# A change to a kernel

A Trainium2 kernel in Tile for eight cores. Each change is traced through the code before it is run; then its result is given, and at the end why.

## The inputs

From the reference program:

~~~python
kernel_name = 'mk_conv_seq_d2_conv_nchw128_84f03d'
~~~

The reference program's inputs, by name, type and shape, before any split over the cores:

~~~text
x: bfloat16 [4, 128, 64, 64]
L0_conv_norm_w: bfloat16 [128]
L0_conv_norm_b: bfloat16 [128]
L0_conv_qkv_w: bfloat16 [384, 128]
L0_conv_qkv_b: bfloat16 [384]
L0_conv_proj_w: bfloat16 [128, 128]
L0_conv_proj_b: bfloat16 [128]
L1_conv_w1: bfloat16 [128, 128, 3, 3]
L1_conv_alpha1: bfloat16 [1]
L1_conv_gamma1: bfloat16 [128]
L1_conv_beta1: bfloat16 [128]
L1_conv_w2: bfloat16 [128, 128, 3, 3]
L1_conv_alpha2: bfloat16 [1]
L1_conv_gamma2: bfloat16 [128]
L1_conv_beta2: bfloat16 [128]
~~~

## The kernel

This version passes the check below.

~~~python
import contextlib
import numpy as np
import concourse.bass as bass
from concourse import mybir
from concourse.kernels.custom_comms.operand import get_peer_info
from concourse.libnrt import PhysicalAddress, logical_to_physical_core_id
F32 = mybir.dt.float32
BF16 = mybir.dt.bfloat16
ACTF = mybir.ActivationFunctionType
ALU = mybir.AluOpType
NCHUNK = 4
CH = 512
NKB = 32
DV = 3072
EPS = 1e-5
SC = 32.0 ** -0.5
SAFE = 33.5
KIF = 22
GROUPS8 = [list(range(8))]
def input_shard_spec():
    return {"x": (("core_a", "core_b"), None, None, None)}
def _consts(nc):
    p = np.arange(128)
    ident = np.eye(128, dtype=np.float32)
    grp = (p[:, None] // 16 == p[None, :] // 16).astype(np.float32) / 16.0
    sel = np.zeros((128, 3), np.float32)
    for r in range(8):
        sel[2 * r, 0] = -0.125
        sel[2 * r + 1, 1] = 0.125
        sel[2 * r, 2] = 0.125
    head = (p[:, None] // 32 == np.arange(4)[None, :]).astype(np.float32)
    allc = np.concatenate([ident, grp, sel, head], axis=1)
    return nc.inline_tensor(allc, name="const_pack")
def kernel(tc, ins, outs):
    nc = tc.nc
    x = ins["x"]
    out = outs[0]
    V, S, T, G = nc.vector, nc.scalar, nc.tensor, nc.gpsimd
    const_d = _consts(nc)
    mk_d = nc.inline_tensor(np.tile(np.array([[0.0, 1.0], [1.0, 0.0]], np.float32)[:, None, :], (1, 128, 1)), name="mk_tab")
    pid = nc.sync.partition_id()
    half_sp = pid % 2
    with (
        tc.sbuf_pool(name="persist", bufs=1) as pp,
        tc.sbuf_pool(name="work", bufs=2) as wp,
        tc.sbuf_pool(name="pexp", bufs=5) as ep,
        tc.psum_pool(name="ps", bufs=1) as ps,
    ):
        PE, POOL = mybir.EngineType.PE, mybir.EngineType.Pool
        xt = pp.tile([128, 4096], BF16, name="xt")
        xo = pp.tile([128, 2048], BF16, name="xo")
        xf = x[0].rearrange("c h w -> c (h w)")
        cpk = pp.tile([128, 263], F32, name="cpk")
        wqkv = pp.tile([128, 3, 128], BF16, name="wqkv")
        wproj = pp.tile([128, 128], BF16, name="wproj")
        vr = pp.tile([16, 128], BF16, name="vr")
        alr = pp.tile([1, 2], BF16, name="alr")
        mk = pp.tile([128, 2], F32, name="mk")
        w1r = pp.tile([128, 1152], BF16, name="w1r")
        w2r = pp.tile([128, 1152], BF16, name="w2r")
        def row(r, ap, eng=nc.gpsimd):
            eng.dma_start(out=vr[r : r + 1, :], in_=ap.rearrange("(o c) -> o c", o=1))
        for i in range(4):
            nc.sync.dma_start(out=xt[:, i * 1024 : (i + 1) * 1024], in_=xf[:, i * 1024 : (i + 1) * 1024])
        nc.sync.dma_start(out=cpk[:], in_=const_d[:, :])
        nc.sync.dma_start(out=wqkv[:], in_=ins["L0_conv_qkv_w"].rearrange("(t o) c -> o t c", t=3))
        row(0, ins["L0_conv_norm_w"])
        row(1, ins["L0_conv_norm_b"])
        nc.gpsimd.dma_start(out=vr[2:5, :], in_=ins["L0_conv_qkv_b"].rearrange("(t c) -> t c", t=3))
        xs = x[0, :, bass.ds(half_sp * 32, 32), :].rearrange("c h w -> c (h w)")
        nc.sync.dma_start(out=xo[:], in_=xs)
        row(5, ins["L0_conv_proj_b"])
        row(6, ins["L1_conv_gamma1"])
        row(7, ins["L1_conv_beta1"])
        row(8, ins["L1_conv_gamma2"])
        row(9, ins["L1_conv_beta2"])
        nc.gpsimd.dma_start(out=alr[:, 0:1], in_=ins["L1_conv_alpha1"].rearrange("(a o) -> a o", o=1))
        nc.gpsimd.dma_start(out=alr[:, 1:2], in_=ins["L1_conv_alpha2"].rearrange("(a o) -> a o", o=1))
        nc.sync.dma_start(out=wproj[:], in_=ins["L0_conv_proj_w"][:, :])
        nc.sync.dma_start(out=w1r[:], in_=ins["L1_conv_w1"].rearrange("o i a b -> o (i a b)"))
        nc.sync.dma_start(out=w2r[:], in_=ins["L1_conv_w2"].rearrange("o i a b -> o (i a b)"))
        nc.sync.dma_start(out=mk[:], in_=mk_d[bass.ds(half_sp, 1), :, :].rearrange("a p f -> (a p) f"))
        pidv = nc.vector.partition_id()
        partner = (pidv // 2) * 2 + (1 - pidv % 2)
        identf = cpk[:, 0:128]
        grpf = cpk[:, 128:256]
        sel = cpk[0:16, 256:259]
        warm = pp.tile([1, 2], F32, name="warm")
        V.memset(warm[:], 0.0)
        S.preload_act_table_set("natural_log_exp_and_others")
        S.activation(out=warm[:, 1:2], in_=warm[:, 0:1], func=ACTF.Exp)
        ones = pp.tile([128, 32], BF16, name="ones")
        V.memset(ones[:], 1.0)
        onesr = pp.tile([1, 128], BF16, name="onesr")
        V.memset(onesr[:], 1.0)
        wdat = pp.tile([128, 512], BF16, name="wdat")
        V.memset(wdat[:], 0.0)
        grp_one = pp.tile([4, 1], F32, name="grp_one")
        V.memset(grp_one[:], 1.0)
        headb = pp.tile([128, 4], BF16, name="headb")
        ident = pp.tile([128, 128], BF16, name="ident")
        S.copy(out=ident[:], in_=identf)
        V.tensor_copy(out=headb[:], in_=cpk[:, 259:263])
        def psa(nm="sa"):
            return ps.tile([128, 2048], F32, name=nm, tag="sa")
        def psb(nm="sb"):
            return ps.tile([128, 1024], F32, name=nm, tag="sb")
        def misc(nm="misc"):
            return ps.tile([128, 512], F32, name=nm, tag="misc")
        st = pp.tile([128, 6, 6], F32, name="st")
        mea = pp.tile([128, 2], F32, name="mea")
        meb = pp.tile([128, 2], F32, name="meb")
        junk = pp.tile([128, 1024], BF16, name="junk")
        for i, s0 in enumerate((0, 512, 1024, 2560, 3072, 3584)):
            V.bn_stats(out=st[:, i, :], in_=xt[:, s0 : s0 + 512])
        S.activation(out=junk[:], in_=xt[:, 1536:2560], func=ACTF.Copy, scale=1.0 / 4096.0, accum_out=meb[:, 0:1])
        S.activation(out=junk[:], in_=xt[:, 1536:2560], func=ACTF.Square, scale=1.0 / 64.0, accum_out=meb[:, 1:2])
        V.bn_aggr(out=mea[:], in_=st[:].rearrange("p a b -> p (a b)"))
        V.scalar_tensor_tensor(out=mea[:, 1:2], in0=mea[:, 0:1], scalar=mea[:, 0:1], in1=mea[:, 1:2], op0=ALU.mult, op1=ALU.add)
        me = pp.tile([128, 2], F32, name="me")
        V.scalar_tensor_tensor(out=me[:], in0=mea[:], scalar=DV / 4096.0, in1=meb[:], op0=ALU.mult, op1=ALU.add)
        wU = pp.tile([128, 384], BF16, name="wU")
        wS = pp.tile([128, 384], BF16, name="wS")
        wpT = pp.tile([128, 128], BF16, name="wpT")
        vf = pp.tile([128, 10], F32, name="vf")
        alf = pp.tile([128, 2], F32, name="alf")
        kT = [pp.tile([128, 4096], BF16, name=f"kT{p}") for p in range(2)]
        qT = [pp.tile([128, 2048], BF16, name=f"qT{p}") for p in range(2)]
        va = pp.tile([128, NKB, 128], BF16, name="va")
        qbias = pp.tile([128, 1], F32, name="qbias")
        gs = pp.tile([128, 2], F32, name="gs")
        gBb = pp.tile([128, 1], BF16, name="gBb")
        xpad = pp.tile([128, 68, 66], BF16, name="xpad")
        h1 = pp.tile([128, 34, 66], BF16, name="h1")
        cw = [pp.tile([128, 9, 128], BF16, name=f"cw{j}") for j in range(2)]
        qbs = [pp.tile([128, 1152], BF16, name=f"wqb{j}") for j in range(2)]
        qfs = [pp.tile([128, 1152], F32, name=f"wq{j}") for j in range(2)]
        pb = pp.tile([128, 1], F32, name="pb")
        bnp = pp.tile([128, 2, 4], F32, name="bnp")
        bst = [pp.tile([128, 6, 6], F32, name=f"bst{j}") for j in range(2)]
        y1 = [pp.tile([128, 512], F32, name=f"y1_{j}") for j in range(3)]
        ye = pp.tile([128, 256], F32, name="ye")
        halo_s = pp.tile([128, 256], BF16, name="halo_s")
        halo_r = pp.tile([128, 8, 256], BF16, name="halo_r")
        pieces = ((0, 256), (256, 512), (512, 1024), (1024, 1536), (1536, 2048))
        gat = [pp.tile([128, 8, q1 - q0], BF16, name=f"gat{k}") for k, (q0, q1) in enumerate(pieces)]
        def rsqrt(dst, src):
            S.activation(out=dst, in_=src, func=ACTF.Ln)
            S.activation(out=dst, in_=dst, func=ACTF.Exp, scale=-0.5)
        region = contextlib.ExitStack()
        region.enter_context(tc.manual_schedule(engines={PE, POOL}))
        if True:
            def keep_warm(bank, n, w=512):
                for _ in range(n):
                    T.matmul(bank[:, 0:w], lhsT=wdat[:, 0:128], rhs=wdat[:, 0:w], start=True, stop=True)
            wb = psa("warmup")
            keep_warm(wb, 20)
            mt = ps.tile([128, 1024], BF16, name="mt", tag="misc")
            for t in range(3):
                T.transpose(mt[:, t * 128 : (t + 1) * 128], wqkv[:, t, :], ident[:])
            S.copy(out=wU[:], in_=mt[:, 0:384])
            mv5 = ps.tile([128, 1024], BF16, name="mv5", tag="sb")
            T.transpose(mv5[:, 0:5], vr[0:5, :], ident[0:5, 0:5])
            V.tensor_copy(out=vf[:, 0:5], in_=mv5[:, 0:5])
            gst = ps.tile([128, 512], F32, name="gst", tag="acc")
            T.matmul(gst[:, 0:2], lhsT=grpf, rhs=me[:], start=True, stop=True)
            keep_warm(wb, 7)
            V.tensor_copy(out=gs[:], in_=gst[:, 0:2])
            nvg = pp.tile([128, 6], F32, name="nvg")
            V.scalar_tensor_tensor(out=nvg[:, 0:1], in0=gs[:, 0:1], scalar=gs[:, 0:1], in1=gs[:, 1:2], op0=ALU.mult, op1=ALU.subtract)
            V.tensor_scalar(out=nvg[:, 1:2], in0=nvg[:, 0:1], scalar1=-1.0, scalar2=0.0, op0=ALU.mult, op1=ALU.max)
            V.tensor_scalar_add(out=nvg[:, 2:3], in0=nvg[:, 1:2], scalar1=EPS)
            rsqrt(nvg[:, 3:4], nvg[:, 2:3])
            V.tensor_scalar_mul(out=nvg[:, 4:5], in0=nvg[:, 3:4], scalar1=vf[:, 0:1])
            V.tensor_scalar_mul(out=wS[:, 128:256], in0=wU[:, 128:256], scalar1=nvg[:, 4:5])
            V.tensor_scalar_mul(out=wS[:, 0:128], in0=wU[:, 0:128], scalar1=nvg[:, 4:5])
            V.scalar_tensor_tensor(out=nvg[:, 0:1], in0=gs[:, 0:1], scalar=nvg[:, 4:5], in1=vf[:, 1:2], op0=ALU.mult, op1=ALU.subtract)
            V.tensor_scalar_mul(out=gBb[:], in0=nvg[:, 0:1], scalar1=-1.0)
            V.tensor_scalar_mul(out=wS[:, 256:384], in0=wU[:, 256:384], scalar1=nvg[:, 4:5])
            flat = [t_[:].rearrange("p a b -> p (a b)") for t_ in gat]
            sqk, pslow, ptr, sqq = flat[4], flat[3], flat[2], flat[1]
            G.memset(xpad[:, 0:36, :], 0.0)
            G.memset(h1[:], 0.0)
            def even_odd(t_, i, o, n=2):
                return t_[:, i * 512 : (i + 1) * 512].rearrange("p (a o k) -> p a o k", a=2, o=2)[:, :, o, :]
            def square(dst, src, i):
                cols = slice(i * 512, (i + 1) * 512)
                G.tensor_mul(out=dst[:, cols], in0=src[:, cols], in1=src[:, cols])
            flag = pp.tile([1, 1], mybir.dt.int32, name="flag")
            def guard():
                m = misc()
                for b in range(48):
                    src = sqk[:, b * 128 : (b + 1) * 128] if b < 32 else sqq[:, (b - 32) * 128 : (b - 31) * 128]
                    T.matmul(m[:, 4 * b : 4 * b + 4], lhsT=src, rhs=headb[:], start=True, stop=True)
                    if b % 16 == 15:
                        yield
                mxn = pp.tile([128, 8], F32, name="mxn")
                V.tensor_reduce(out=mxn[:, 0:4], in_=m[:, 0:128].rearrange("p (b h) -> p h b", h=4), axis=mybir.AxisListType.X, op=ALU.max)
                V.tensor_reduce(out=mxn[:, 4:8], in_=m[:, 128:192].rearrange("p (b h) -> p h b", h=4), axis=mybir.AxisListType.X, op=ALU.max)
                yield "evac"
                m = misc()
                for j in range(2):
                    T.transpose(m[0:4, j * 128 : (j + 1) * 128], mxn[:, 4 * j : 4 * j + 4], identf)
                kq = pp.tile([4, 4], F32, name="kq")
                V.tensor_reduce(out=kq[:, 0:2], in_=m[0:4, 0:256].rearrange("p (j t) -> p j t", j=2), axis=mybir.AxisListType.X, op=ALU.max)
                V.tensor_mul(out=kq[:, 2:3], in0=kq[:, 0:1], in1=kq[:, 1:2])
                V.tensor_scalar(out=kq[:, 3:4], in0=kq[:, 2:3], scalar1=(SAFE / SC) ** 2, scalar2=0.0, op0=ALU.is_le, op1=ALU.add)
                yield "evac"
                m = misc()
                T.matmul(m[0:1, 0:1], lhsT=kq[:, 3:4], rhs=grp_one[:], start=True, stop=True)
                V.tensor_scalar(out=flag[:], in0=m[0:1, 0:1], scalar1=3.5, scalar2=0.0, op0=ALU.is_ge, op1=ALU.add)
                yield "evac"
            def make_k(i):
                m = misc()
                T.matmul(m[:], lhsT=wS[:, 128:256], rhs=xt[:, i * 512 : (i + 1) * 512], start=True, stop=True)
                V.tensor_copy(out=kT[0][:, i * 512 : (i + 1) * 512], in_=m[:])
                V.tensor_copy(out=even_odd(kT[1][64:128], i, 1), in_=even_odd(kT[0][0:64], i, 1))
                V.tensor_copy(out=even_odd(kT[1][0:64], i, 0), in_=even_odd(kT[0][64:128], i, 0))
                square(sqk, kT[0], i)
                yield
            def make_q(i, tile=None):
                m = misc() if tile is None else tile
                cols = slice(i * 512, (i + 1) * 512)
                T.matmul(m[:, 0:512], lhsT=wS[:, 0:128], rhs=xo[:, cols], start=True, stop=True)
                V.tensor_scalar_add(out=qT[0][:, cols], in0=m[:, 0:512], scalar1=qbias[:])
                V.tensor_copy(out=qT[1][64:128, cols], in_=qT[0][0:64, cols])
                V.tensor_copy(out=qT[1][0:64, cols], in_=qT[0][64:128, cols])
                square(sqq, qT[0], i)
                yield
            def make_v(i):
                m = misc()
                for j in range(4):
                    kb = 4 * i + j
                    T.matmul(m[:, j * 128 : (j + 1) * 128], lhsT=xt[:, kb * 128 : (kb + 1) * 128], rhs=wS[:, 256:384], start=True, stop=True)
                V.tensor_copy(out=va[:, 4 * i : 4 * i + 4, :], in_=m[:].rearrange("p (a b) -> p a b", a=4))
                yield
            def quant():
                m = misc()
                T.matmul(m[:, 0:2], lhsT=onesr[:], rhs=alr[:], start=True, stop=True)
                V.tensor_copy(out=alf[:], in_=m[:, 0:2])
                V.reciprocal(out=bnp[:, :, 0], in_=alf[:])
                neg = pp.tile([128, 2], F32, name="neg")
                V.tensor_scalar_mul(out=neg[:], in0=bnp[:, :, 0], scalar1=-1.0)
                V.tensor_max(out=neg[:], in0=neg[:], in1=bnp[:, :, 0])
                V.tensor_mul(out=bnp[:, :, 1], in0=neg[:], in1=alf[:])
                V.tensor_mul(out=neg[:], in0=neg[:], in1=neg[:])
                V.tensor_scalar_mul(out=bnp[:, :, 2], in0=neg[:], scalar1=64.0 * EPS)
                for j in range(2):
                    wr = (w1r, w2r)[j]
                    q = qfs[j]
                    E = G
                    E.tensor_scalar(out=q[:], in0=wr[:], scalar1=bnp[:, j, 0:1], scalar2=3.0, op0=ALU.mult, op1=ALU.min)
                    E.tensor_scalar(out=q[:], in0=q[:], scalar1=-4.0, scalar2=3072.0, op0=ALU.max, op1=ALU.add)
                    E.tensor_scalar(out=q[:], in0=q[:], scalar1=-3072.0, scalar2=12582912.0, op0=ALU.add, op1=ALU.add)
                    E.tensor_scalar(out=qbs[j][:], in0=q[:], scalar1=-12582912.0, scalar2=0.0, op0=ALU.add, op1=ALU.add)
                yield "evac"
            def params():
                m = ps.tile([128, 1024], BF16, name="mt", tag="misc")
                T.transpose(m[:, 0:128], wproj[:], ident[:])
                T.transpose(m[:, 128:138], vr[0:10, :], ident[0:10, 0:10])
                V.tensor_copy(out=wpT[:], in_=m[:, 0:128])
                V.tensor_copy(out=vf[:, 5:10], in_=m[:, 133:138])
                yield "evac"
                m = misc()
                T.matmul(m[:, 0:1], lhsT=wU[:, 256:384], rhs=gBb[:], start=True, stop=True)
                vb = pp.tile([128, 1], BF16, name="vb")
                V.tensor_add(out=vb[:], in0=m[:, 0:1], in1=vf[:, 4:5])
                yield "evac"
                m = misc()
                T.matmul(m[:, 0:1], lhsT=wpT[:], rhs=vb[:], start=True, stop=True)
                V.tensor_add(out=pb[:], in0=m[:, 0:1], in1=vf[:, 5:6])
                for j in range(2):
                    V.scalar_tensor_tensor(out=bnp[:, j, 3:4], in0=bnp[:, j, 1:2], scalar=8.0, in1=vf[:, 6 + 2 * j : 7 + 2 * j], op0=ALU.mult, op1=ALU.mult)
                yield
            def conv_tr(j, taps):
                m = ps.tile([128, 1024], BF16, name="mt", tag="misc")
                for n, t in enumerate(taps):
                    T.transpose(m[:, n * 128 : (n + 1) * 128], qbs[j][:].rearrange("p (i t) -> p i t", t=9)[:, :, t], ident[:])
                V.tensor_copy(out=cw[j][:, taps[0] : taps[-1] + 1, :], in_=m[:, 0 : len(taps) * 128].rearrange("p (a b) -> p a b", b=128))
                yield "evac" if len(taps) < 3 else None
            def conv_taps(dst, j, src, r0, nr):
                for t in range(9):
                    kh, kw = t // 3, t % 3
                    T.matmul(dst, lhsT=cw[j][:, t, :], rhs=src[:, r0 + kh : r0 + kh + nr, kw : kw + 64], start=(t == 0), stop=(t == 8))
                    yield
            def conv1_piece(c):
                r0, nr, k = {0: (1, 6, 0), 1: (7, 8, 1), 3: (25, 6, 2)}[c]
                m = misc()
                yield from conv_taps(m[:, 0 : nr * 64], 0, xpad, r0 + 1, nr)
                V.bn_stats(out=bst[0][:, k, :], in_=m[:, 0 : nr * 64])
                V.tensor_copy(out=y1[k][:, 0 : nr * 64], in_=m[:, 0 : nr * 64])
            def halo():
                G.tensor_copy(out=halo_s[:, 0:128].rearrange("p (a b) -> p a b", a=2), in_=xpad[:, 2:4, 1:65])
                G.tensor_copy(out=halo_s[:, 128:256].rearrange("p (a b) -> p a b", a=2), in_=xpad[:, 32:34, 1:65])
                with tc.collective(replica_groups=GROUPS8, shared_outs=[halo_r[:]], sems=1) as cc:
                    (recv,) = cc.sems
                    inc = cc.remote_dma_broadcast_einops(halo_r[:], halo_s[:], remote_sem=recv, repeat="R p f -> S p R f")
                    cc.wait_inc(recv, inc, acquire=[halo_r[:]])
                for r0, q0, k in ((0, 128, 0), (34, 0, 1)):
                    V.tensor_scalar_mul(
                        out=xpad[:, r0 : r0 + 2, 1:65],
                        in0=halo_r[:, bass.ds(partner, 1), q0 : q0 + 128].rearrange("p o (a b) -> p (o a) b", a=2),
                        scalar1=mk[:, k : k + 1],
                    )
                yield "evac"
            def edge_rows():
                m = misc()
                for t in range(9):
                    kh, kw = t // 3, t % 3
                    T.matmul(m[:, 0:256], lhsT=cw[0][:, t, :], rhs=xpad[:, kh : kh + 64, :].rearrange("p (e a) b -> p e a b", e=2)[:, :, 0:2, kw : kw + 64], start=(t == 0), stop=(t == 8))
                    yield
                V.bn_stats(out=bst[0][:, 3, :], in_=m[:, 64:192])
                V.tensor_copy(out=ye[:], in_=m[:, 0:256])
            def proj(c):
                m = misc()
                T.matmul(m[:], lhsT=wpT[:], rhs=atc[c][:], start=True, stop=True)
                resid(c, m[:], 0, 512)
                yield
            def resid(c, src, lo, n):
                r0 = 2 + 8 * c + lo // 64
                V.scalar_tensor_tensor(
                    out=xpad[:, r0 : r0 + n // 64, 1:65],
                    in0=src.rearrange("p (a b) -> p a b", b=64),
                    scalar=pb[:],
                    in1=xo[:, c * 512 + lo : c * 512 + lo + n].rearrange("p (a b) -> p a b", b=64),
                    op0=ALU.add,
                    op1=ALU.add,
                )
            sweeps = [(c, p) for c in (0, 3, 1, 2) for p in range(2)]
            units = [(s, kb) for s in range(8) for kb in range(NKB)]
            groups = []
            i = 0
            while i < len(units):
                n = 2 if len(groups) % 2 == 0 else 1
                groups.append(units[i : i + n])
                i += n
            NG = len(groups)
            s_t, p_t, acc, atc = {}, {}, {}, {}
            def emit_scores(g, n_fill=0, t=None):
                if t is None:
                    t = psa() if g % 2 == 0 else psb()
                keep_warm(t, n_fill, 384)
                s_t[g] = t
                for n, (s, kb) in enumerate(groups[g]):
                    c, p = sweeps[s]
                    for h in range(2):
                        r = 64 * (kb % 2) + 32 * h
                        T.matmul(
                            t[:, (2 * n + h) * CH : (2 * n + h + 1) * CH],
                            lhsT=kT[p ^ (kb % 2)][r : r + 32, kb * 128 : (kb + 1) * 128],
                            rhs=qT[p ^ (kb % 2)][r : r + 32, c * CH : (c + 1) * CH],
                            start=True,
                            stop=True,
                        )
            def emit_exp(g):
                n = len(groups[g])
                w = 2048 if g % 2 == 0 else 1024
                nm = "pa" if g % 2 == 0 else "pb"
                pt = ep.tile([128, w], BF16, name=nm, tag=nm)
                p_t[g] = pt
                S.activation(out=pt[:, 0 : n * 1024], in_=s_t.pop(g)[:, 0 : n * 1024], func=ACTF.Exp, scale=SC)
            def emit_pv(g, n):
                pt = p_t[g]
                s, kb = groups[g][n]
                c, p = sweeps[s]
                if s not in acc:
                    acc[s] = ps.tile([128, 512], F32, name="acc", tag="acc")
                a = acc[s]
                for h in range(2):
                    hh = 2 * p + h
                    rv = 64 * p + 32 * h
                    ro = 64 * (1 - p) + 32 * h
                    rhs = pt[:, (2 * n + h) * CH : (2 * n + h + 1) * CH]
                    T.matmul(a[rv : rv + 32, :], lhsT=va[:, kb, 32 * hh : 32 * hh + 32], rhs=rhs, start=(kb == 0), stop=(kb == NKB - 1), tile_position=(0, rv))
                    T.matmul(a[ro : ro + 32, :], lhsT=ones[:], rhs=rhs, start=(kb == 0), stop=(kb == NKB - 1), tile_position=(0, ro))
                if kb == NKB - 1 and s < 7:
                    finish_sweep(s)
            def finish_sweep(s):
                c, p = sweeps[s]
                a = acc.pop(s)
                cp = wp.tile([128, 512], F32, name="cp", tag="cp")
                V.tensor_copy(out=cp[:], in_=a[:])
                rec = wp.tile([128, 512], F32, name="rec", tag="rec")
                lo, hi = 64 * p, 64 * (1 - p)
                if p == 0:
                    atc[c] = wp.tile([128, 512], BF16, name="at", tag="at")
                V.reciprocal(out=rec[lo : lo + 64, :], in_=cp[hi : hi + 64, :])
                V.tensor_mul(out=atc[c][lo : lo + 64, :], in0=cp[lo : lo + 64, :], in1=rec[lo : lo + 64, :])
                if p == 1:
                    add_bg(now[0] + 3, proj(c))
                    add_bg(now[0] + 4, conv1_piece(c))
                    if c == 3:
                        add_bg(now[0] + 5, halo())
                        add_bg(now[0] + 15, edge_rows())
            later = []
            def add_bg(period, gen):
                later.append((period, gen))
                later.sort(key=lambda e: e[0])
            now = [0]
            m0, b0 = misc(), psb()
            qb2 = ps.tile([128, 512], F32, name="qb2", tag="acc")
            T.matmul(m0[:], lhsT=wS[:, 128:256], rhs=xt[:, 0:512], start=True, stop=True)
            T.matmul(b0[:, 0:512], lhsT=wS[:, 0:128], rhs=xo[:, 0:512], start=True, stop=True)
            T.matmul(b0[:, 512:513], lhsT=wU[:, 0:128], rhs=gBb[:], start=True, stop=True)
            T.matmul(qb2[:], lhsT=wS[:, 0:128], rhs=xo[:, 0:512], start=True, stop=True)
            V.tensor_add(out=qbias[:], in0=b0[:, 512:513], in1=vf[:, 2:3])
            S.copy(out=kT[0][:, 0:512], in_=m0[:])
            S.copy(out=even_odd(kT[1][64:128], 0, 1), in_=even_odd(m0[0:64], 0, 1))
            S.activation(out=qT[1][64:128, 0:512], in_=qb2[0:64, :], func=ACTF.Identity, bias=qbias[0:64])
            V.tensor_scalar_add(out=qT[0][:, 0:512], in0=b0[:, 0:512], scalar1=qbias[:])
            V.tensor_copy(out=qT[1][0:64, 0:512], in_=qT[0][64:128, 0:512])
            V.tensor_copy(out=even_odd(kT[1][0:64], 0, 0), in_=even_odd(kT[0][64:128], 0, 0))
            square(sqk, kT[0], 0)
            square(sqq, qT[0], 0)
            head_bg = []
            for i in range(1, 8):
                head_bg += [make_k(i), make_v(i - 1)]
            head_bg.append(make_v(7))
            add_bg(8, make_q(1))
            add_bg(9, make_q(2))
            add_bg(9, make_q(3))
            add_bg(10, quant())
            add_bg(11, guard())
            add_bg(12, params())
            for k, taps in enumerate(([0, 1, 2, 3], [4, 5, 6, 7], [8])):
                add_bg(22 + k, conv_tr(0, taps))
            for k, taps in enumerate(([0, 1, 2, 3], [4, 5, 6, 7], [8])):
                add_bg(45 + k, conv_tr(1, taps))
            cur = [None]
            def bg_step():
                if head_bg:
                    for _ in head_bg.pop(0):
                        pass
                    return 1
                if cur[0] is None and later and later[0][0] <= now[0]:
                    cur[0] = later.pop(0)[1]
                while cur[0] is not None:
                    r = next(cur[0], "end")
                    if r != "end":
                        return 0 if r == "evac" else 1
                    cur[0] = later.pop(0)[1] if later and later[0][0] <= now[0] else None
                return 0
            def fallback():
                AX = mybir.AxisListType.X
                fst = pp.tile([128, 8], F32, name="fst")
                ob = pp.tile([128, 128], BF16, name="ob")
                obT = pp.tile([128, 128], BF16, name="obT")
                qz = pp.tile([128, 128], BF16, name="qz")
                oacc = pp.tile([128, 128], F32, name="oacc")
                def half_scores(n):
                    t = psa("fs")
                    for j in range(4):
                        k0 = (4 * n + j) * 512
                        T.matmul(t[:, j * 512 : (j + 1) * 512], lhsT=qz[:], rhs=kT[0][:, k0 : k0 + 512], start=True, stop=True)
                    return t
                with tc.For_i(0, 16) as i:
                    qs = bass.ds(i * 128, 128)
                    V.memset(oacc[:], 0.0)
                    with tc.For_i(0, 4) as hh:
                        mask = cpk[:, bass.ds(hh + 259, 1)]
                        V.tensor_scalar_mul(out=qz[:], in0=qT[0][:, qs], scalar1=mask)
                        t = half_scores(0)
                        V.tensor_reduce(out=fst[:, 0:1], in_=t[:], axis=AX, op=ALU.max)
                        t = half_scores(1)
                        V.tensor_reduce(out=fst[:, 1:2], in_=t[:], axis=AX, op=ALU.max)
                        V.tensor_max(out=fst[:, 2:3], in0=fst[:, 0:1], in1=fst[:, 1:2])
                        V.tensor_scalar_mul(out=fst[:, 3:4], in0=fst[:, 2:3], scalar1=-SC)
                        S.activation(out=pslow[:, 2048:4096], in_=t[:], func=ACTF.Exp, scale=SC, bias=fst[:, 3:4], accum_out=fst[:, 4:5])
                        t = half_scores(0)
                        S.activation(out=pslow[:, 0:2048], in_=t[:], func=ACTF.Exp, scale=SC, bias=fst[:, 3:4], accum_out=fst[:, 5:6])
                        V.tensor_add(out=fst[:, 6:7], in0=fst[:, 4:5], in1=fst[:, 5:6])
                        V.reciprocal(out=fst[:, 7:8], in_=fst[:, 6:7])
                        for n in range(2):
                            u = ps.tile([128, 2048], BF16, name="ft", tag="sb")
                            for j in range(16):
                                kb = 16 * n + j
                                T.transpose(u[:, j * 128 : (j + 1) * 128], pslow[:, kb * 128 : (kb + 1) * 128], ident[:])
                            V.tensor_copy(out=ptr[:, n * 2048 : (n + 1) * 2048], in_=u[:])
                        m = misc("fo")
                        for kb in range(NKB):
                            T.matmul(m[:, 0:128], lhsT=ptr[:, kb * 128 : (kb + 1) * 128], rhs=va[:, kb, :], start=(kb == 0), stop=(kb == NKB - 1))
                        V.tensor_scalar_mul(out=ob[:], in0=m[:, 0:128], scalar1=fst[:, 7:8])
                        u = ps.tile([128, 2048], BF16, name="fu", tag="sb")
                        T.transpose(u[:, 0:128], ob[:], ident[:])
                        V.scalar_tensor_tensor(out=oacc[:], in0=u[:, 0:128], scalar=mask, in1=oacc[:], op0=ALU.mult, op1=ALU.add)
                    V.tensor_copy(out=obT[:], in_=oacc[:])
                    m = misc("fp")
                    T.matmul(m[:, 0:128], lhsT=wpT[:], rhs=obT[:], start=True, stop=True)
                    V.scalar_tensor_tensor(out=xo[:, qs], in0=m[:, 0:128], scalar=pb[:], in1=xo[:, qs], op0=ALU.add, op1=ALU.add)
                for t_ in [wpT, pb, qT[0], qT[1]] + list(atc.values()) + [p_t[g] for g in sorted({g for g, _ in pvq})]:
                    V.memset(t_[:], 0.0)
                for t_ in acc.values():
                    V.memset(t_[:], 1.0)
            pvq = []
            LAG = 2
            for k in range((NG + 1) // 2):
                now[0] = k
                if k == KIF - 1:
                    safe = nc.values_load(flag[0:1, 0:1], min_val=0, max_val=1)
                if k == KIF:
                    keep_warm(misc("fill"), 4)
                    region.close()
                    with tc.If(safe < 1):
                        fallback()
                    region.enter_context(tc.manual_schedule(engines={PE, POOL}))
                emit_scores(2 * k)
                emit_exp(2 * k)
                busy_pe = bool(head_bg)
                tb = None
                if busy_pe:
                    bg_step()
                    if k < 2:
                        tb = psb()
                        keep_warm(tb, 2 - k)
                n_pv = min(4, len(pvq) - LAG)
                n_bg, done_pv = None, 0
                for j in range(n_pv):
                    if j and groups[pvq[0][0]][pvq[0][1]][1] == 0:
                        break
                    emit_pv(*pvq.pop(0))
                    done_pv += 1
                    if j == 1:
                        if busy_pe:
                            emit_scores(2 * k + 1, 0, tb)
                            emit_exp(2 * k + 1)
                        n_bg = bg_step()
                if n_bg is None:
                    if busy_pe:
                        emit_scores(2 * k + 1, 0, tb)
                        emit_exp(2 * k + 1)
                    n_bg = bg_step()
                n_fill = 0 if busy_pe else max(0, 5 - done_pv - n_bg)
                pvq += [(2 * k, n) for n in range(len(groups[2 * k]))]
                if 2 * k + 1 < NG:
                    if not busy_pe:
                        emit_scores(2 * k + 1, n_fill)
                        emit_exp(2 * k + 1)
                    pvq += [(2 * k + 1, n) for n in range(len(groups[2 * k + 1]))]
            for e in pvq:
                emit_pv(*e)
            for gen in [cur[0]] + [e[1] for e in later]:
                for _ in gen or ():
                    pass
            c, p = sweeps[7]
            a = acc.pop(7)
            lo, hi = 64 * p, 64 * (1 - p)
            m = psb("plast")
            dmy = psa("dmy")
            keep_warm(dmy, 4)
            t1 = misc("t1")
            conv_t1 = conv_taps(t1[:, 0:256], 0, xpad, 16, 4)
            for n, (q0, w) in enumerate(((0, 256), (256, 256))):
                r_ = wp.tile([128, 512], F32, name="rec", tag="rec")[lo : lo + 64, q0 : q0 + w]
                S.activation(out=r_, in_=a[hi : hi + 64, q0 : q0 + w], func=ACTF.Ln)
                S.activation(out=r_, in_=r_, func=ACTF.Exp, scale=-1.0)
                V.tensor_mul(out=atc[c][lo : lo + 64, q0 : q0 + w], in0=a[lo : lo + 64, q0 : q0 + w], in1=r_)
                if n:
                    for _ in range(4):
                        next(conv_t1)
                T.matmul(m[:, 512 * n : 512 * n + w], lhsT=wpT[:], rhs=atc[c][:, q0 : q0 + w], start=True, stop=True)
                if n == 0:
                    keep_warm(dmy, 2)
                resid(c, m[:, 512 * n : 512 * n + w], q0, w)
            for _ in conv_t1:
                pass
            t2 = ps.tile([128, 512], F32, name="t2", tag="acc")
            for _ in conv_taps(t2[:, 0:384], 0, xpad, 20, 6):
                pass
            V.bn_stats(out=bst[0][:, 4, :], in_=t1[:, 0:256])
            V.bn_stats(out=bst[0][:, 5, :], in_=t2[:, 0:384])
            keep_warm(dmy, 3)
            def bn_exchange(j, npieces, bank):
                gamma, beta, eps = bnp[:, j, 3:4], vf[:, 7 + 2 * j : 8 + 2 * j], bnp[:, j, 2:3]
                bmv = pp.tile([128, 2], F32, name=f"bmv{j}")
                V.bn_aggr(out=bmv[:], in_=bst[j][:, 0:npieces, :].rearrange("p a b -> p (a b)"))
                V.scalar_tensor_tensor(out=bmv[:, 1:2], in0=bmv[:, 0:1], scalar=bmv[:, 0:1], in1=bmv[:, 1:2], op0=ALU.mult, op1=ALU.add)
                srecv = pp.tile([128, 8, 2], F32, name=f"srecv{j}")
                with tc.collective(replica_groups=GROUPS8, shared_outs=[srecv[:]], sems=1) as cc:
                    (recv,) = cc.sems
                    inc = cc.remote_dma_broadcast_einops(srecv[:], bmv[:], remote_sem=recv, repeat="R p f -> S p R f")
                    cc.wait_inc(recv, inc, acquire=[srecv[:]])
                if j == 0:
                    keep_warm(dmy, 14)
                g2 = pp.tile([128, 4], F32, name=f"g2_{j}")
                V.tensor_reduce(out=g2[:, 0:2], in_=srecv[:].rearrange("p r f -> p f r"), axis=mybir.AxisListType.X, op=ALU.add)
                V.tensor_mul(out=g2[:, 2:3], in0=g2[:, 0:1], in1=g2[:, 0:1])
                nv = pp.tile([128, 6], F32, name=f"nv{j}")
                V.scalar_tensor_tensor(out=nv[:, 0:1], in0=g2[:, 1:2], scalar=8.0, in1=g2[:, 2:3], op0=ALU.mult, op1=ALU.subtract)
                V.tensor_scalar(out=nv[:, 1:2], in0=nv[:, 0:1], scalar1=0.0, scalar2=eps, op0=ALU.max, op1=ALU.add)
                rsqrt(nv[:, 3:4], nv[:, 1:2])
                V.tensor_scalar(out=nv[:, 2:3], in0=g2[:, 0:1], scalar1=gamma, scalar2=-0.125, op0=ALU.mult, op1=ALU.mult)
                V.tensor_scalar_mul(out=nv[:, 4:5], in0=nv[:, 3:4], scalar1=gamma)
                E = V if j == 0 else G
                E.tensor_scalar(out=nv[:, 5:6], in0=nv[:, 2:3], scalar1=nv[:, 3:4], scalar2=beta, op0=ALU.mult, op1=ALU.add)
                return nv
            nv = bn_exchange(0, 6, psb("bnx0"))
            A1, B1 = nv[:, 4:5], nv[:, 5:6]
            abm = pp.tile([128, 4], F32, name="abm")
            def rows3(ap):
                return ap.rearrange("p (a b) -> p a b", b=64)
            def h_act(r, src, k=None):
                sc, bi = (A1, B1) if k is None else (abm[:, 2 * k : 2 * k + 1], abm[:, 2 * k + 1 : 2 * k + 2])
                n = src.shape[-1] // 64
                S.activation(out=h1[:, r : r + n, 1:65], in_=rows3(src), func=ACTF.Relu, scale=sc, bias=bi)
            def h_dve(r, src):
                w = src.shape[-1]
                z = wp.tile([128, 512], BF16, name="hz", tag="hz")[:, 0:w]
                V.tensor_scalar(out=z, in0=src, scalar1=A1, scalar2=B1, op0=ALU.mult, op1=ALU.add)
                V.tensor_scalar_max(out=h1[:, r : r + w // 64, 1:65], in0=rows3(z), scalar1=0.0)
            h_act(8, y1[1][:, 0:256])
            h_act(12, y1[1][:, 256:384])
            h_dve(14, y1[1][:, 384:512])
            h_dve(20, t2[:, 0:384])
            h_act(16, t1[:, 0:256])
            h_act(26, y1[2][:, 0:384])
            V.tensor_scalar_mul(out=abm[:, 0:2], in0=nv[:, 4:6], scalar1=mk[:, 0:1])
            V.tensor_scalar_mul(out=abm[:, 2:4], in0=nv[:, 4:6], scalar1=mk[:, 1:2])
            S.activation(out=h1[:, 1:33:31, 1:65], in_=rows3(ye[:, 64:192]), func=ACTF.Relu, scale=A1, bias=B1)
            h_act(33, ye[:, 192:256], 1)
            h_act(0, ye[:, 0:64], 0)
            h_dve(2, y1[0][:, 0:384])
            c2b = psb("c2b")
            b2 = {1: c2b[:, 0:512]}
            n_st = 0
            for r0, nr in ((8, 4), (12, 4)):
                for _ in conv_taps(b2[1][:, (r0 - 8) * 64 : (r0 - 8 + nr) * 64], 1, h1, r0, nr):
                    pass
            V.bn_stats(out=bst[1][:, 0, :], in_=b2[1])
            for i, t_ in ((2, misc("c2c")), (3, ps.tile([128, 512], F32, name="c2d", tag="acc"))):
                b2[i] = t_[:]
                for _ in conv_taps(b2[i], 1, h1, 8 * i, 8):
                    pass
                V.bn_stats(out=bst[1][:, i - 1, :], in_=b2[i])
            c2s = psa("c2s")
            b2[0] = (c2s[:, 0:256], c2b[:, 512:768])
            for n in range(2):
                for _ in conv_taps(b2[0][n], 1, h1, 4 * n, 4):
                    pass
                V.bn_stats(out=bst[1][:, 3 + n, :], in_=b2[0][n])
            nv = bn_exchange(1, 5, c2s[:, 512:1024])
            A2, B2 = nv[:, 4:5], nv[:, 5:6]
            fin = [pp.tile([128, q1 - q0], BF16, name=f"fin{k}") for k, (q0, q1) in enumerate(pieces)]
            spare = [wp.tile([128, 512], F32, name="ftmp", tag="ftmp") for _ in range(2)] + y1
            for src, q0, w, k in ((b2[0][0], 0, 256, 0), (b2[0][1], 256, 256, 1), (b2[1], 512, 512, 2), (b2[2], 1024, 512, 3), (b2[3], 1536, 512, 4)):
                tmp = spare.pop(0)
                r0 = 2 + q0 // 64
                V.scalar_tensor_tensor(out=rows3(tmp[:, 0:w]), in0=rows3(src), scalar=A2, in1=xpad[:, r0 : r0 + w // 64, 1:65], op0=ALU.mult, op1=ALU.add)
                f0 = q0 - pieces[k][0]
                S.activation(out=fin[k][:, f0 : f0 + w], in_=tmp[:, 0:w], func=ACTF.Relu, bias=B2)
            region.close()
            region.enter_context(tc.manual_schedule(engines={PE, POOL, mybir.EngineType.SP}))
            of = out.rearrange("b c (h r) w -> c b h (r w)", h=2)
            for k, (q0, q1) in enumerate(pieces):
                nc.sync.dma_start(out=of[:, 0, 0, q0:q1], in_=fin[k][:])
            with tc.collective(replica_groups=GROUPS8, shared_outs=[g_[:] for g_ in gat], sems=5) as cc:
                sems = cc.sems
                for arm in tc.SwitchCoreId([POOL, mybir.EngineType.SP], n=128):
                    rank = arm.logical % 8
                    base = arm.logical - rank
                    def peer(r):
                        return PhysicalAddress.from_phys(logical_to_physical_core_id(base + r, arm.node_id_4), node_id=arm.node_id_4)
                    if rank == 0:
                        cc.wait_entry_barrier(synchronizes=[g_[:] for g_ in gat])
                        for k, (q0, q1) in enumerate(pieces):
                            total = sum(bin(get_peer_info(peer(r), arm.pa).peer_dma_mask).count("1") for r in range(1, 8))
                            cc.wait_inc(sems[k], total, acquire=[gat[k][:]])
                            nc.sync.dma_start(out=of[:, 0:4, 1, q0:q1], in_=gat[k][:, 1:8:2, :])
                            nc.sync.dma_start(out=of[:, 1:4, 0, q0:q1], in_=gat[k][:, 2:8:2, :])
                    else:
                        info = get_peer_info(arm.pa, peer(0))
                        for k in range(len(pieces)):
                            cc.remote_dma(gat[k][:, rank, :], fin[k][:], remote_sem=sems[k], pid=info.peer_pid, routing_id=info.peer_routing_id, dma_engine_mask=info.peer_dma_mask)
        region.close()
~~~

## The check

Each version is built for the chip and then run in the instruction-level simulator with its race detector on. The run must end, and the outputs must be finite and agree with the reference within bounds. A version can fail by a data race, a semaphore race, a deadlock, NaN or inf, wrong values, a read of memory that it has not written, or a refusal by the build. The simulator fills memory that was never written with NaN and refuses most reads of bytes that still belong to an earlier tile. Tile gives a tile its slot at its first write; tiles of one tag take their slots in the order in which the code first writes them, while other ready work may be reordered; a deadlock over slots is found when the kernel is built. The race detector takes semaphore waits and drains, with what follows from them, as order. Queue order serves between TensorE's matmuls and transposes, except in the row-tile case below; on another engine it does not order a compute instruction's write after an earlier compute instruction's read, whatever the distance. It also counts as data races, when nothing orders them, two engines on one PSUM bank and 32-partition quadrant, reads included; two matmuls from different row tiles of one tiling mode into one bank and quadrant; and two Pool instructions in which different Q7 cores both read or both write the same 16 partitions, the cores being counted from each operand's start partition. A wait on an engine's compute instruction covers its earlier compute instructions. Most reads of SBUF or PSUM bytes last written under another tensor's name are refused, padding included.

## Change 1, to the kernel above

~~~diff
--- before.py
+++ after.py
@@ -139,6 +139,7 @@
         bnp = pp.tile([128, 2, 4], F32, name="bnp")
         bst = [pp.tile([128, 6, 6], F32, name=f"bst{j}") for j in range(2)]
         y1 = [pp.tile([128, 512], F32, name=f"y1_{j}") for j in range(3)]
+        yt = pp.tile([128, 256], F32, name="yt")
         ye = pp.tile([128, 256], F32, name="ye")
         halo_s = pp.tile([128, 256], BF16, name="halo_s")
         halo_r = pp.tile([128, 8, 256], BF16, name="halo_r")
@@ -284,11 +285,11 @@
                     T.matmul(dst, lhsT=cw[j][:, t, :], rhs=src[:, r0 + kh : r0 + kh + nr, kw : kw + 64], start=(t == 0), stop=(t == 8))
                     yield
             def conv1_piece(c):
-                r0, nr, k = {0: (1, 6, 0), 1: (7, 8, 1), 3: (25, 6, 2)}[c]
+                r0, nr, k = {0: (1, 6, 0), 1: (7, 8, 1), 3: (25, 6, 2), 2: (15, 4, 4)}[c]
                 m = misc()
                 yield from conv_taps(m[:, 0 : nr * 64], 0, xpad, r0 + 1, nr)
                 V.bn_stats(out=bst[0][:, k, :], in_=m[:, 0 : nr * 64])
-                V.tensor_copy(out=y1[k][:, 0 : nr * 64], in_=m[:, 0 : nr * 64])
+                V.tensor_copy(out=(yt if k == 4 else y1[k])[:, 0 : nr * 64], in_=m[:, 0 : nr * 64])
             def halo():
                 G.tensor_copy(out=halo_s[:, 0:128].rearrange("p (a b) -> p a b", a=2), in_=xpad[:, 2:4, 1:65])
                 G.tensor_copy(out=halo_s[:, 128:256].rearrange("p (a b) -> p a b", a=2), in_=xpad[:, 32:34, 1:65])
@@ -311,10 +312,10 @@
                     yield
                 V.bn_stats(out=bst[0][:, 3, :], in_=m[:, 64:192])
                 V.tensor_copy(out=ye[:], in_=m[:, 0:256])
-            def proj(c):
-                m = misc()
-                T.matmul(m[:], lhsT=wpT[:], rhs=atc[c][:], start=True, stop=True)
-                resid(c, m[:], 0, 512)
+            def proj(c, lo, n):
+                m = misc()
+                T.matmul(m[:, 0:n], lhsT=wpT[:], rhs=atc[c][:, lo : lo + n], start=True, stop=True)
+                resid(c, m[:, 0:n], lo, n)
                 yield
             def resid(c, src, lo, n):
                 r0 = 2 + 8 * c + lo // 64
@@ -326,43 +327,54 @@
                     op0=ALU.add,
                     op1=ALU.add,
                 )
-            sweeps = [(c, p) for c in (0, 3, 1, 2) for p in range(2)]
-            units = [(s, kb) for s in range(8) for kb in range(NKB)]
+            sweeps = [(c, p, 0, CH) for c in (0, 3, 1, 2) for p in range(2)]
+            sweeps[7:] = [(2, 1, 0, 256), (2, 1, 256, 256)]
+            LAST = len(sweeps) - 1
+            units = [(s, kb) for s in range(len(sweeps)) for kb in range(NKB)]
             groups = []
             i = 0
             while i < len(units):
-                n = 2 if len(groups) % 2 == 0 else 1
-                groups.append(units[i : i + n])
-                i += n
+                w = sweeps[units[i][0]][3]
+                n = (2 if len(groups) % 2 == 0 else 1) * CH // w
+                groups.append([u for u in units[i : i + n] if sweeps[u[0]][3] == w])
+                i += len(groups[-1])
             NG = len(groups)
             s_t, p_t, acc, atc = {}, {}, {}, {}
+            def col(g, n, h):
+                w = sweeps[groups[g][n][0]][3]
+                if w == CH:
+                    return (2 * n + h) * CH
+                return ((n % 2) * 2 + h) * CH + (n // 2) * w if g % 2 == 0 else h * CH + n * w
             def emit_scores(g, n_fill=0, t=None):
                 if t is None:
                     t = psa() if g % 2 == 0 else psb()
                 keep_warm(t, n_fill, 384)
                 s_t[g] = t
                 for n, (s, kb) in enumerate(groups[g]):
-                    c, p = sweeps[s]
+                    c, p, q0, w = sweeps[s]
                     for h in range(2):
                         r = 64 * (kb % 2) + 32 * h
                         T.matmul(
-                            t[:, (2 * n + h) * CH : (2 * n + h + 1) * CH],
+                            t[:, col(g, n, h) : col(g, n, h) + w],
                             lhsT=kT[p ^ (kb % 2)][r : r + 32, kb * 128 : (kb + 1) * 128],
-                            rhs=qT[p ^ (kb % 2)][r : r + 32, c * CH : (c + 1) * CH],
+                            rhs=qT[p ^ (kb % 2)][r : r + 32, c * CH + q0 : c * CH + q0 + w],
                             start=True,
                             stop=True,
                         )
             def emit_exp(g):
-                n = len(groups[g])
-                w = 2048 if g % 2 == 0 else 1024
+                n, w = len(groups[g]), sweeps[groups[g][0][0]][3]
                 nm = "pa" if g % 2 == 0 else "pb"
-                pt = ep.tile([128, w], BF16, name=nm, tag=nm)
+                pt = ep.tile([128, 2048 if g % 2 == 0 else 1024], BF16, name=nm, tag=nm)
                 p_t[g] = pt
-                S.activation(out=pt[:, 0 : n * 1024], in_=s_t.pop(g)[:, 0 : n * 1024], func=ACTF.Exp, scale=SC)
+                def used(t):
+                    if w < CH and g % 2 == 0 and n < 4:
+                        return t[:].rearrange("p (b c) -> p b c", c=CH)[:, :, 0:w]
+                    return t[:, 0 : n * 2 * w]
+                S.activation(out=used(pt), in_=used(s_t.pop(g)), func=ACTF.Exp, scale=SC)
             def emit_pv(g, n):
                 pt = p_t[g]
                 s, kb = groups[g][n]
-                c, p = sweeps[s]
+                c, p, q0, w = sweeps[s]
                 if s not in acc:
                     acc[s] = ps.tile([128, 512], F32, name="acc", tag="acc")
                 a = acc[s]
@@ -370,25 +382,25 @@
                     hh = 2 * p + h
                     rv = 64 * p + 32 * h
                     ro = 64 * (1 - p) + 32 * h
-                    rhs = pt[:, (2 * n + h) * CH : (2 * n + h + 1) * CH]
-                    T.matmul(a[rv : rv + 32, :], lhsT=va[:, kb, 32 * hh : 32 * hh + 32], rhs=rhs, start=(kb == 0), stop=(kb == NKB - 1), tile_position=(0, rv))
-                    T.matmul(a[ro : ro + 32, :], lhsT=ones[:], rhs=rhs, start=(kb == 0), stop=(kb == NKB - 1), tile_position=(0, ro))
-                if kb == NKB - 1 and s < 7:
+                    rhs = pt[:, col(g, n, h) : col(g, n, h) + w]
+                    T.matmul(a[rv : rv + 32, 0:w], lhsT=va[:, kb, 32 * hh : 32 * hh + 32], rhs=rhs, start=(kb == 0), stop=(kb == NKB - 1), tile_position=(0, rv))
+                    T.matmul(a[ro : ro + 32, 0:w], lhsT=ones[:], rhs=rhs, start=(kb == 0), stop=(kb == NKB - 1), tile_position=(0, ro))
+                if kb == NKB - 1 and s < LAST:
                     finish_sweep(s)
             def finish_sweep(s):
-                c, p = sweeps[s]
+                c, p, q0, w = sweeps[s]
                 a = acc.pop(s)
                 cp = wp.tile([128, 512], F32, name="cp", tag="cp")
-                V.tensor_copy(out=cp[:], in_=a[:])
+                V.tensor_copy(out=cp[:, 0:w], in_=a[:, 0:w])
                 rec = wp.tile([128, 512], F32, name="rec", tag="rec")
                 lo, hi = 64 * p, 64 * (1 - p)
                 if p == 0:
                     atc[c] = wp.tile([128, 512], BF16, name="at", tag="at")
-                V.reciprocal(out=rec[lo : lo + 64, :], in_=cp[hi : hi + 64, :])
-                V.tensor_mul(out=atc[c][lo : lo + 64, :], in0=cp[lo : lo + 64, :], in1=rec[lo : lo + 64, :])
+                V.reciprocal(out=rec[lo : lo + 64, 0:w], in_=cp[hi : hi + 64, 0:w])
+                V.tensor_mul(out=atc[c][lo : lo + 64, q0 : q0 + w], in0=cp[lo : lo + 64, 0:w], in1=rec[lo : lo + 64, 0:w])
                 if p == 1:
-                    add_bg(now[0] + 3, proj(c))
-                    add_bg(now[0] + 4, conv1_piece(c))
+                    add_bg(now[0] + w // 256, proj(c, 0, w))
+                    add_bg(now[0] + w // 256 + 1, conv1_piece(c))
                     if c == 3:
                         add_bg(now[0] + 5, halo())
                         add_bg(now[0] + 15, edge_rows())
@@ -512,24 +524,25 @@
                     if k < 2:
                         tb = psb()
                         keep_warm(tb, 2 - k)
-                n_pv = min(4, len(pvq) - LAG)
+                f = CH // sweeps[groups[2 * k][0][0]][3]
+                n_pv = min(4 * f, len(pvq) - LAG * f)
                 n_bg, done_pv = None, 0
                 for j in range(n_pv):
                     if j and groups[pvq[0][0]][pvq[0][1]][1] == 0:
                         break
                     emit_pv(*pvq.pop(0))
                     done_pv += 1
-                    if j == 1:
+                    if j == f:
                         if busy_pe:
                             emit_scores(2 * k + 1, 0, tb)
                             emit_exp(2 * k + 1)
-                        n_bg = bg_step()
+                        n_bg = sum(bg_step() for _ in range(2 * f - 1))
                 if n_bg is None:
                     if busy_pe:
                         emit_scores(2 * k + 1, 0, tb)
                         emit_exp(2 * k + 1)
-                    n_bg = bg_step()
-                n_fill = 0 if busy_pe else max(0, 5 - done_pv - n_bg)
+                    n_bg = sum(bg_step() for _ in range(2 * f - 1))
+                n_fill = 0 if busy_pe else max(0, 5 - done_pv // f - n_bg)
                 pvq += [(2 * k, n) for n in range(len(groups[2 * k]))]
                 if 2 * k + 1 < NG:
                     if not busy_pe:
@@ -541,32 +554,22 @@
             for gen in [cur[0]] + [e[1] for e in later]:
                 for _ in gen or ():
                     pass
-            c, p = sweeps[7]
-            a = acc.pop(7)
+            c, p, q0, w = sweeps[LAST]
+            a = acc.pop(LAST)
             lo, hi = 64 * p, 64 * (1 - p)
             m = psb("plast")
             dmy = psa("dmy")
-            keep_warm(dmy, 4)
-            t1 = misc("t1")
-            conv_t1 = conv_taps(t1[:, 0:256], 0, xpad, 16, 4)
-            for n, (q0, w) in enumerate(((0, 256), (256, 256))):
-                r_ = wp.tile([128, 512], F32, name="rec", tag="rec")[lo : lo + 64, q0 : q0 + w]
-                S.activation(out=r_, in_=a[hi : hi + 64, q0 : q0 + w], func=ACTF.Ln)
-                S.activation(out=r_, in_=r_, func=ACTF.Exp, scale=-1.0)
-                V.tensor_mul(out=atc[c][lo : lo + 64, q0 : q0 + w], in0=a[lo : lo + 64, q0 : q0 + w], in1=r_)
-                if n:
-                    for _ in range(4):
-                        next(conv_t1)
-                T.matmul(m[:, 512 * n : 512 * n + w], lhsT=wpT[:], rhs=atc[c][:, q0 : q0 + w], start=True, stop=True)
-                if n == 0:
-                    keep_warm(dmy, 2)
-                resid(c, m[:, 512 * n : 512 * n + w], q0, w)
-            for _ in conv_t1:
-                pass
-            t2 = ps.tile([128, 512], F32, name="t2", tag="acc")
+            keep_warm(dmy, 5)
+            r_ = wp.tile([128, 512], F32, name="rec", tag="rec")[lo : lo + 64, 0:w]
+            S.activation(out=r_, in_=a[hi : hi + 64, 0:w], func=ACTF.Ln)
+            S.activation(out=r_, in_=r_, func=ACTF.Exp, scale=-1.0)
+            V.tensor_mul(out=atc[c][lo : lo + 64, q0 : q0 + w], in0=a[lo : lo + 64, 0:w], in1=r_)
+            T.matmul(m[:, 0:w], lhsT=wpT[:], rhs=atc[c][:, q0 : q0 + w], start=True, stop=True)
+            keep_warm(dmy, 3)
+            resid(c, m[:, 0:w], q0, w)
+            t2 = misc("t2")
             for _ in conv_taps(t2[:, 0:384], 0, xpad, 20, 6):
                 pass
-            V.bn_stats(out=bst[0][:, 4, :], in_=t1[:, 0:256])
             V.bn_stats(out=bst[0][:, 5, :], in_=t2[:, 0:384])
             keep_warm(dmy, 3)
             def bn_exchange(j, npieces, bank):
@@ -611,7 +614,7 @@
             h_act(12, y1[1][:, 256:384])
             h_dve(14, y1[1][:, 384:512])
             h_dve(20, t2[:, 0:384])
-            h_act(16, t1[:, 0:256])
+            h_act(16, yt[:])
             h_act(26, y1[2][:, 0:384])
             V.tensor_scalar_mul(out=abm[:, 0:2], in0=nv[:, 4:6], scalar1=mk[:, 0:1])
             V.tensor_scalar_mul(out=abm[:, 2:4], in0=nv[:, 4:6], scalar1=mk[:, 1:2])
@@ -626,7 +629,7 @@
                 for _ in conv_taps(b2[1][:, (r0 - 8) * 64 : (r0 - 8 + nr) * 64], 1, h1, r0, nr):
                     pass
             V.bn_stats(out=bst[1][:, 0, :], in_=b2[1])
-            for i, t_ in ((2, misc("c2c")), (3, ps.tile([128, 512], F32, name="c2d", tag="acc"))):
+            for i, t_ in ((2, ps.tile([128, 512], F32, name="c2c", tag="acc")), (3, misc("c2d"))):
                 b2[i] = t_[:]
                 for _ in conv_taps(b2[i], 1, h1, 8 * i, 8):
                     pass
~~~

### Trace

1. The hunks, in order.
   - `yt` is a new 128x256 F32 persist tile.
   - `conv1_piece` gains key 2: `(15, 4, 4)`, tag misc, `bst[0]` slot 4, output to `yt`.
   - `proj` takes `lo, n`.
   - `sweeps` become 4-tuples. The last sweep splits into (2,1,0,256) and (2,1,256,256), and `LAST` is 8.
   - `groups` hold twice as many units when w is 256. `col` places them in sa and sb.
   - `emit_scores` and `emit_pv` use `col` and w, `emit_exp` and `finish_sweep` use w. proj and conv are queued earlier.
   - The main loop gets the factor f for pops, lag and background steps.
   - The tail does one 256-wide half. t1 goes, and t2 moves from acc to misc.
   - `h_act(16, yt[:])` replaces the t1 read. c2c and c2d swap tags.

2. Space. The large persist tiles (xt, kT, qT, va, gat, xpad, h1, weights, y1, halo and so on) come to about 134 KB, pexp to 30720, work to 16384, and fin plus small tiles to under 8 KB. That is near 190,000 bytes of roughly 212,992. The 1024 bytes of `yt` fit. PSUM is still 4+2+1+1 banks.

3. Groups by hand. Sweeps 0 to 6 give 224 full units. Pairs of groups take 3, so groups 0..147 take 222 and group 148 (even) takes the last two. Group 149 (odd) has n = 1*512//256 = 2 and holds half units h0, h1. Group 150 holds h2..h5, 151 holds h6, h7, and so on. Groups 158/159 end at h31 and 160 starts at h32. Group 170 gets the two left, h62 and h63. NG is 171, as before, so k runs 0..85. No group mixes widths.

4. Do the changed queue times disturb the first part? For k up to 74, f is 1, so `j == f` and the single background step are the old ones. Unit 63 pops at k=22, after the fallback. proj(0) then has period 24 and is appended behind conv_tr's 24; the sort is stable, so `cw[0]` is complete before conv1_piece(0) at 25. Sweep 3 ends at k=44: proj 46, conv 47, halo 49, edge 59. proj(3) still precedes halo. The order closes.

5. Pops near the change. Before k=74, 217 units are popped. k=74 pops 3. k=75 has f=2 and n_pv = min(8, 6-4) = 2. k=76 pops units 222 and 223 and breaks at h0, which ends sweep 6. k=77 pops h0..h7, k=78 h8..h15, k=79 h16..h21, k=80 h22..h27, and k=81 h28..h31 before breaking at h32. The live pa tiles at k=77 are 150, 152 and 154, within the five buffers. No slot cycle appears.

6. Is `atc[2]` complete when read? Sweep 6 (p=0) writes rows 0:64, all 512 columns. Sweep 7 writes rows 64:128, columns 0:256, from `cp[:, 0:w]`, which was just copied. proj(2,0,256), at k=82, reads columns 0:256 only. The tail writes columns 256:512 of rows 64:128 before its matmul. No unwritten byte is read.

7. Does conv1_piece(2) read finished rows? It uses `r0 + 1` = 16 and nr=4, so rows 16..21. Rows 16 and 17 come from c=1. `resid(2, ..., 0, 256)` writes rows 18..21. It is queued at 83, after proj. Nine taps run three per k at 83, 84 and 85, and the drain loop runs `bn_stats` and the copy into `yt`. That fills `bst[0]` slot 4, and slot 5 comes from t2. Both precede bn_aggr.

8. Tail tags. `misc("t2")` follows the drained conv tile. t2 is read by `h_dve(20, t2[:, 0:384])` before c2d in misc is written. c2c in acc follows the last reads of `acc[8]`. These chains end in reads already emitted, so they close.

9. `emit_exp` coverage. A four-unit even group fills all 2048 columns. Group 170 has n=2, written at columns 0, 512, 1024 and 1536, 256 each, and `[:, :, 0:w]` reads exactly those. An odd half group fills 0:1024. Nothing unwritten is read.

10. Which row tile writes which bank in an even half group? The lhsT starts at `r = 64 * (kb % 2) + 32 * h` with K=32, so the row tile is r. The column is `((n % 2) * 2 + h) * CH + (n // 2) * w`. Units n and n+2 share a bank and have the same kb parity, hence the same r. For group 150: n=0, h=0 is kb 2, row 0, bank 0; n=2, h=0 is kb 4, row 0, bank 0. The four row tiles keep four banks. That closes.

11. The same question for an odd half group, where `col` gives `h * CH + n * w`. Group 149 (kb 0 and 1 of sweep 7), tile sb:
    - n=0, h=0: row tile 0, columns 0:256, bank 0.
    - n=0, h=1: row tile 32, columns 512:768, bank 1.
    - n=1, h=0: kb=1, r=64, columns 256:512, bank 0.
    - n=1, h=1: r=96, columns 768:1024, bank 1.
    
    Bank 0 is written from row tiles 0 and 64, bank 1 from 32 and 96. Each output covers all 128 partitions, so every quadrant is shared.

12. Does something order those pairs? Between n=0, h=0 and n=1, h=0 stands only the other h's matmul; `keep_warm(t, n_fill, 384)` comes before all four. The only consumer, the Exp, comes after all four, so no wait returns to TensorE between them. Queue order does not serve across row tiles of one tiling mode in one bank and quadrant. The Trainium skill's PSUM page says different row tiles may not access one bank at once, that software must synchronise them, and that hardware raised the collision from four fp32 columns up. Here there are 256. Disjoint columns do not help, since the conflict is by bank and quadrant.

13. Did this exist before? In the old odd groups there was one unit: h=0 in bank 0 and h=1 in bank 1, one row tile per bank. Reuse of the bank by the next odd group, of another parity, passes through the Exp's read of the tile. The pairing within a tile is new. It recurs in every odd group 149..169.

14. PV matmuls take K=128 (`va[:, kb, ...]` and `ones[:]`) with tile_position row 0. They differ only in column tile, in different quadrants, so they add no row-tile conflict.

15. Weighing. Space, group count, queue order, conv rows and tail tags all close. The bank sharing of step 11 is certain on every schedule: it depends on the fixed PE issue order, on `col` and on the row tile `r`. Values would probably be right otherwise, and no earlier fault was found. The forecast is a PSUM bank conflict between row tiles at group 149, reported as a data race.

Verdict before the run: it fails with a data race (chance of passing: 6 in 100).

### Result

The version failed with a data race.

~~~text
concourse.bass_interp.WorkerRaceCondition: Worker process crashed during simulation: 1 (exit code 1), 2 (exit code 1), 3 (exit code 1), 4 (exit code 1), 5 (exit code 1), 6 (exit code 1), 7 (exit code 1), 8 (exit code 1)
Worker 1 raised bass_rust.PsumBankConflict: PSUM bank conflict (core 0): PE WRITE(sb_2643) and the earlier PE WRITE(sb_2643) both use PSUM bank 5, partitions 0-31, and nothing orders them: the earlier instruction is PE instruction #3218 and engine PE is only synchronized with PE instructions through #3180. PSUM collision: two Tensor Engine matmuls from different row tiles (stationary operands at SBUF partitions 0 and 64, tiling mode 32x128) write the same PSUM bank quadrant (partitions 0-127 and 0-127) without ordering. The PE array runs different row tiles of one tiling mode concurrently; on  [cut]
Prior Instruction I-2645 :  PE Matmult out=[dt.float32@sb_2643_set:[[1024, 128], [1, 256]]] in=[dt.bfloat16@qT1_181_set+1024:[[2048, 32], [1, 256]], dt.bfloat16@kT1_179_set:[[4096, 32], [1, 128]]] start_tensor_calc=True stop_tensor_calc=True tile_size=(32, 128) tile_position=(0, 0) ldweights=False  layer=timed_kernel
Current Instruction I-2647 :  PE Matmult out=[dt.float32@sb_2643_set+256:[[1024, 128], [1, 256]]] in=[dt.bfloat16@qT0_180_set+132096:[[2048, 32], [1, 256]], dt.bfloat16@kT0_178_set+262272:[[4096, 32], [1, 128]]] start_tensor_calc=True stop_tensor_calc=True tile_size=(32, 128) tile_position=(64, 0) ldweights=False  layer=timed_kernel
Prior Instruction Traceback:
File "kernel.py", line 549, in kernel
emit_scores(2 * k + 1, n_fill)
File "kernel.py", line 357, in emit_scores
T.matmul(
~~~

## Trying a fix

Steps 11 and 12 found this. `sb_2643` is group 149's tile: I-2645 is n=0, h=0, and I-2647, at column offset +256, is n=1, h=0. Their stationary partitions 0 and 64 are the two row tiles, sharing bank 5. The collision sentence is cut after "on".

~~~diff
--- before.py
+++ after.py
@@ -353,10 +353,11 @@
                 for n, (s, kb) in enumerate(groups[g]):
                     c, p, q0, w = sweeps[s]
+                    e = p if w < CH and g % 2 else kb % 2
                     for h in range(2):
-                        r = 64 * (kb % 2) + 32 * h
+                        r = 64 * e + 32 * h
                         T.matmul(
                             t[:, col(g, n, h) : col(g, n, h) + w],
-                            lhsT=kT[p ^ (kb % 2)][r : r + 32, kb * 128 : (kb + 1) * 128],
-                            rhs=qT[p ^ (kb % 2)][r : r + 32, c * CH + q0 : c * CH + q0 + w],
+                            lhsT=kT[p ^ e][r : r + 32, kb * 128 : (kb + 1) * 128],
+                            rhs=qT[p ^ e][r : r + 32, c * CH + q0 : c * CH + q0 + w],
                             start=True,
                             stop=True,
~~~

In odd half groups e is 1, so both units read `kT[0]` and `qT[0]`, complete for every block, at rows 64 and 96. Bank 0 of the tile then sees only row tile 64 and bank 1 only row tile 96, where queue order serves. Even groups already pair equal parities. No space, instruction or semaphore is added. The remaining risk is a fault in the half-sweep tail that the early stop hid; the trace closes those chains. Chance of passing: 88 in 100.

The patched version passed the check.

The run confirms a clean check with the patch as it stands; it was not run on a chip. It cures the fault, giving up only the alternation of row halves between the two units of an odd half group. No other place needs mending. In the forecast, "Bank 0 of the tile then sees only row tile 64" holds for the score matmuls alone: `keep_warm(t, n_fill, 384)` may write that bank before them.

## Why change 1 failed

The rule is in the message and on the Trainium skill's PSUM page: matmuls of different row tiles of one tiling mode must not write one bank and quadrant unordered. Before the change an odd group had one unit, so the scores of each bank came from one row tile. A chip would be harmed: the page measured error 1004 for such writes from four fp32 columns up.

The trace in hindsight. The forecast was right. Step 11 decided it by placing two row tiles in one bank, and step 12 found nothing ordering them. Recounted, 148 groups take 222 units, group 170 gets h62 and h63, and the odd groups 149..169 of the failing version all pair an even kb with an odd one. The failing run settles the bank conflict. The pass of the patched version supports the closings on space, `yt`, the queue periods and the t2/c2c tag swap, which the patch leaves alone.

To carry over. When a change packs more small-K matmuls into one PSUM bank, list for each bank and 32-partition quadrant the tiling mode and the stationary operand's start partition of every matmul that writes there. Two different row tiles of one tiling mode conflict there, even at disjoint columns, unless a wait that covers the earlier matmul or an explicit drain stands between the two.
